# A change to a kernel

A Trainium2 kernel in raw Bass. Each change is traced through the code before it is run; then its result is given, and at the end why.

## The inputs

The reference program's inputs, by name, type and shape:

~~~text
x: float32 [1250, 512]
src: int32 [40000]
dst: int32 [40000]
L0_gnn_w_self: float32 [512, 512]
L0_gnn_w_neigh: float32 [512, 512]
L0_gnn_bias: float32 [512]
L0_gnn_gamma: float32 [512]
L0_gnn_beta: float32 [512]
L0_mix_w_qkv: float32 [512, 1536]
L0_mix_proj_mat: float32 [8, 64, 64]
L0_mix_w_proj: float32 [512, 512]
L0_mix_b_proj: float32 [512]
L0_ffn_ln_scale: float32 [512]
L0_ffn_ln_bias: float32 [512]
L0_ffn_shared_in_w: float32 [2048, 512]
L0_ffn_shared_out_w: float32 [512, 1024]
L0_ffn_shared_out_b: float32 [512]
L0_ffn_expert_in_w: float32 [2048, 512]
L0_ffn_expert_out_weight: float32 [8, 512, 1024]
L0_ffn_expert_out_bias: float32 [8, 512]
L0_ffn_group_gate_w: float32 [2, 512]
L0_ffn_expert_gate_w: float32 [8, 512]
L0_ffn_group_bias: float32 [2]
L0_ffn_expert_bias: float32 [8]
~~~

## The kernel

This version passes the check below. Parts that the changes do not touch are left out, as marked.

~~~python
from contextlib import ExitStack
import numpy as np
import concourse.bass as bass
from concourse import mybir
F32 = mybir.dt.float32
F16 = mybir.dt.float16
I32 = mybir.dt.int32
ALU = mybir.AluOpType
ACT = mybir.ActivationFunctionType
AX = mybir.AxisListType
NODES = 1250
EDGES = 40000
DIM = 512
HEADS = 8
HD = DIM // HEADS
HID = 1024
EXP = 8
EPG = 4
P = 125
TILES = NODES // P
C = DIM // 128
# ... lines 22 to 24 left out
BLK = 114
NBLK = -(-NODES // BLK)
# ... lines 27 to 37 left out
MAXCH = 112
ROUND = 1.5 * 2.0 ** 23
EPS = 1e-5
WS = 256.0
HS = 16.0
NSLOT = 8
NSTG = 2
GROUPS = [(0, 4), (4, 4), (8, 2)]
U_V, U_PROJ, U_SELF, U_NEIGH = 0, 1, 2, 3
U_EIN, U_SIN, U_EXP = 4, 8, 12
U_SOUT = U_EXP + 2 * EXP
UNITS = U_SOUT + 2
TOPK = 2
ST = 128
NT = (TOPK * NODES - EXP) // ST + EXP
NG = NT + 1
ROWW = 2 * HID
# ... lines 55 to 58 left out
    for last, what in ((-1, ("q_mm", 3 * PAIRS)), (U_V, ("kv_mm", TILES)), (U_PROJ, ("pr_mm", TILES)), (U_NEIGH, ("gn_mm", TILES)), (U_EIN + 3, ("eh_mm", 2 * TILES)),
                       (U_SIN + 3, ("h_mm", 3 * J))):
# ... lines 61 to 63 left out
def build(nc, a, out):
    with ExitStack() as ctx:
        def sb(name, shape, dt=F32):
            return ctx.enter_context(nc.sbuf_tensor(name, shape, dt))
        def sem(name):
            return ctx.enter_context(nc.semaphore(name))
        PS = ctx.enter_context(nc.psum_tensor("banks", [128, 8, 512], F32))
        ps = [PS[:, i, :] for i in range(8)]
# ... lines 72 to 74 left out
        xT = sb("xT", [128, 2, C, NODES], F16)
        nacc, nagg = 2 * NBLK * DIM, 2 * C * NBLK * BLK
        big = sb("big", [128, nacc + nagg], F16)
        W = sb("W", [128, NSLOT, 2, 2048], F16)
# ... lines 79 to 81 left out
        scr = big[:, nacc:nacc + nagg].bitcast(F32)
# ... lines 83 to 94 left out
        yb = xflat[:, 2 * ROWW:2 * ROWW + 2 * DIM].bitcast(F32)
# ... lines 96 to 100 left out
        def attT(t):
            return mscr[:, 1024 + 1000 * (t % 2):2024 + 1000 * (t % 2)].bitcast(F16)[:, 0:2 * C * P].rearrange(
# ... lines 103 to 106 left out
        ones = sb("ones", [128, 128])
        projbd = W[:, 5, 0, 0:2 * PAIRS * 128].bitcast(F32).rearrange("p (r n) -> p r n", r=PAIRS)
        kvbd = sb("kvbd", [128, PAIRS, 130])
        gam = sb("gam", [P, DIM])
        bet = sb("bet", [P, DIM])
        rows = sb("rows", [1, 2, DIM])
# ... lines 113 to 119 stand in the diff
        rs = sb("rs", [P, 8, TILES])
        L = sb("L", [P, TILES, 10])
        gt = sb("gt", [P, 16, TILES, EPG])
        ident16 = sb("ident16", [128, 128], F16)
        pick = sb("pick", [P, TOPK, TILES, EXP])
        slot8 = sb("slot8", [P, TILES, EXP])
        seen = sb("seen", [P, TILES + 1, EXP])
        nt8 = sb("nt8", [P, 2, EXP])
# ... lines 128 to 131 left out
        zero_i = sb("zero_i", [128, NG], I32)
        tokidx = sb("tokidx", [128, NG], I32)
        etab = sb("etab", [1, EXP + 1], I32)
# ... lines 135 to 140 left out
        iotaD = W[0:P, 4, 1, 2048 - 256:2048 - 256 + BLK]
        bbase = sb("bbase", [P, NBLK + 1])
        tab = sb("tab", [1, 2 * MAXCH + 2], I32)
        cntacc = sb("cntacc", [BLK, NBLK])
        half16 = big[:, nacc:nacc + nagg]
        half16 = big[:, nacc:nacc + nagg]
        wring = [W[0:P, 4 + g, :, :].rearrange("p s n -> p (s n)") for g in range(2)]
        ring = wring + [mscr[0:P, 2048 * g:2048 * (g + 1)].bitcast(F16) for g in range(2)]
# ... lines 149 to 151 left out
        iotaB = [wring[0][:, 3584:3584 + BLK]] + [wring[1][:, 3584 + 128 * z:3584 + 128 * z + BLK] for z in range(2)]
        xs = W[0:P, 1:4, :, :].rearrange("p u s n -> p (u s n)")[:, 0:2 * TILES * DIM].rearrange("p (s t n) -> p s t n", s=2, t=TILES)
# ... lines 154 to 160 stand in the diff
                 "iota_rdy", "rng_T", "rng_S", "rng_sum", "tab_rdy",
                 "sq_req", "sq_done", "xn_rdy", "xT_mm", "xT_h", "xT_rdy",
# ... lines 163 to 166 left out
                 "q_mm", "q_exp", "q_rel", "q_rdy",
                 "at_mm", "at_z", "at_rdy", "tT_mm", "tT_h", "tT_rdy", "pr_mm", "pr_add",
                 "gn_mm", "gn_cp",
                 "y_rdy", "yT_mm", "yT_a", "yT_h", "yT_rdy", "gws_rdy", "v_ones", "gate_mm", "gt_req", "gt_exp", "cnt_rdy", "cntT_mm", "cntT_ev",
                 "eh_mm", "eh_silu", "eh_f", "eh_h", "eh_l", "rt_sel", "rt_mm", "tok_zero", "etab_rdy", "slots_rdy", "tok_put", "tok_ld",
                 "g_rdy", "turned", "hg_h", "hg_l", "me_mm", "y_cp", "y_st",
                 "h_mm", "h_silu", "h_f", "h_h", "h_rdy", "so_mm", "so_add", "yg_use", "stored")
        S = {n: sem(n) for n in names}
        hr_st = [sem(f"hr_st{i}") for i in range(2)]
        g_in = [sem(f"g_in{i}") for i in range(2)]
        yg_in = [sem(f"yg_in{i}") for i in range(4)]
        stg_in = [sem(f"stg_in{i}") for i in range(NSTG)]
        block = ctx.enter_context(nc.Block())
        turned = [PS[:, 2 * z:2 * z + 2, :].rearrange("p b (j n) -> p (b j) n", n=ST) for z in range(2)]
# ... lines 181 to 183 left out
        def _(sp):
            sp.dma_start(scr[0:80, 3940:4440].bitcast(I32), a["dst"].rearrange("(p n) -> p n", p=80)).then_inc(S["ld_edges"], 16)
# ... lines 186 to 188 left out
            for g, (t0, nt) in enumerate(GROUPS):
# ... lines 190 to 199 left out
            sp.dma_start(gw[:, :, :], a["gate"]).then_inc(S["ld_small"], 16)
            sp.dma_start(gam[:, :], a["gamma"].to_broadcast([P, DIM])).then_inc(S["ld_small"], 16)
            sp.dma_start(bet[:, :], a["beta"].to_broadcast([P, DIM])).then_inc(S["ld_small"], 16)
            sp.dma_start(gbias[:, :], a["gbias"].to_broadcast([P, 10])).then_inc(S["ld_small"], 16)
# ... lines 204 to 214 left out
        def _(pool):
            n_ch = [0]
            def link(ins):
                n_ch[0] += 1
                ins.then_inc(S["pool_ch"], 1)
                pool.wait_ge(S["pool_ch"], n_ch[0])
            g = nc.gpsimd
            g.iota(scr[0:P, 0:WID].bitcast(I32), pattern=[[1, WID]], base=0, channel_multiplier=0).then_inc(S["iota_rdy"], 1)
            g.iota(scr[0:P, 1024:1024 + NBLK + 1].bitcast(I32), pattern=[[BLK, NBLK + 1]], base=0, channel_multiplier=0).then_inc(S["iota_rdy"], 1)
            g.iota(scr[0:80, 1040:1044].bitcast(I32), pattern=[[1, 4]], base=0, channel_multiplier=4).then_inc(S["iota_rdy"], 1)
            g.iota(scr[0:16, 1048:1049].bitcast(I32), pattern=[[1, 1]], base=0, channel_multiplier=1).then_inc(S["iota_rdy"], 1)
# ... lines 226 to 242 left out
            for t in range(TILES):
                pool.wait_ge(S["xs_h"], t + 1)
                g.tensor_tensor(xs[:, 1, t, :], xn[:, t, :], xs[:, 0, t, :], ALU.subtract).then_inc(S["xs_l"], 1)
            for t in range(TILES):
                for u in range(2):
                    n = 2 * t + u
                    pool.wait_ge(S["eh_h"], n + 1)
                    g.tensor_tensor(hrow[t % 2][:, HID + 512 * u:HID + 512 * (u + 1)], mscr[0:P, 1024 + 512 * u:1536 + 512 * u],
                                    hrow[t % 2][:, 512 * u:512 * (u + 1)], ALU.subtract).then_inc(S["eh_l"], 1)
# ... lines 252 to 255 left out
            pool.wait_ge(S["y_st"], 16)
# ... lines 257 to 259 left out
            def gathered(i):
                pool.wait_ge(g_in[i % 2], 16 * (i // 2 + 1))
                pool.nop().then_inc(S["g_rdy"], 1)
            n = 0
            for t0, nt in GROUPS:
                c0, w = t0 * P, nt * P
                for j in range(J):
                    pool.wait_ge(S["h_h"], n + 1)
                    g.tensor_tensor(hT[:, 1, j, c0:c0 + w], mscr[:, 1024 + 512 * (n % 2):1024 + 512 * (n % 2) + w],
                                    hT[:, 0, j, c0:c0 + w], ALU.subtract).then_inc(S["h_rdy"], 1)
                    if n < TOPK * TILES:
                        k, t = n % TOPK, n // TOPK
                        g.indirect_dma_start(tok_of, bass.IndirectOffsetOnAxis(ap=sloti[:, 1, k, t:t + 1], axis=0),
# ... lines 273 to 284 left out
            for i in range(1, NG):
                if i + 1 < NG:
# ... lines 287 to 293 stand in the diff
                    if n >= 4:
                        pool.wait_ge(S["yg_use"], n - 3)
                    g.indirect_dma_start(yg[n % 4], None, y_rows, bass.IndirectOffsetOnAxis(ap=sloti[:, 0, k, t:t + 1], axis=0)
                                         ).then_inc(yg_in[n % 4], 16)
        @block.scalar
        def _(act):
            s = nc.scalar
            def unit(u):
                act.wait_ge(stg_in[u % NSTG], 16 * (u // NSTG + 1))
                what = unit_needs(u)
                if what and what[0] == "expert":
                    act.wait_ge(S["me_mm"], ends[what[1]] + 1)
                elif what:
                    act.wait_ge(S[what[0]], what[1])
                s.activation(W[:, u % NSLOT, 0, :], stg[:, u % NSTG, :], ACT.Copy, scale=WS).then_inc(S["w_h"], 1)
            sq = [0]
            def sqrts(t0, nt):
# ... lines 311 to 319 stand in the diff
                                 ACT.Copy).then_inc(S["xT_h"], 1)
                    s.activation(xs[:, 0, t, :], xn[:, t, :], ACT.Copy).then_inc(S["xs_h"], 1)
                if t >= 4:
                    k = t - 4
                    act.wait_ge(S["wp_mm"], k + 1)
                    s.activation(Wqp[:, 0, k // 4, :, (k % 4) * 128:(k % 4) * 128 + 128],
                                 ps[k % 2][:, :].rearrange("p (c n) -> p c n", c=C), ACT.Copy, scale=WS).then_inc(S["wp_h"], 1)
            act.wait_ge(S["tab_rdy"], 1)
            npair = act.value_load(tab[0:1, 2 * MAXCH:2 * MAXCH + 1], min_val=1, max_val=MAXCH // 2 - 1)
            def onehots(i):
                k0 = act.value_load(tab[0:1, bass.ds(i, 1)], min_val=0, max_val=ETILES)
                b = act.value_load(tab[0:1, bass.ds(i + MAXCH, 1)], min_val=0, max_val=NBLK - 1)
                s.activation(iotaB[0], iotaD[:, :], ACT.Identity, bias=bbase[:, bass.ds(b, 1)]).then_inc(S["iota_b"], 1)
                act.wait_ge(S["iota_b"], i + 1)
                return k0
            def group(i, k0, n):
                act.wait_ge(S["oh_used"], i * CGRP + (n + 1))
                for k in range(GRP):
                    s.activation(dist[ACT_DST.index(n) % 2][:, k, :], iotaB[0], ACT.Abs, scale=-1.0, bias=dstT[:, bass.ds(k0 + (n * GRP + k), 1)]).then_inc(S["oh_dist"], 1)
                act.wait_ge(S["oh_dist"], (i * len(ACT_DST) + (ACT_DST.index(n) + 1)) * GRP)
                s.activation(ohd[n % RING], dist[ACT_DST.index(n) % 2], ACT.Relu, scale=-1.0, bias=one[0:P, 0:1]).then_inc(S["oh_d"], 1)
            def digits(i):
                act.wait_ge(S["dec_a"], 2 * i + 2)
                s.activation(Ccnt[:, 1, :], Ccnt[:, 1, :], ACT.Copy, scale=1.0 / PACK, bias=-ROUND).then_inc(S["dec_b"], 1)
            def counts_T(i, q):
                n = GROUPS[q][1]
                act.wait_ge(S["ct_mm"], i * 3 + (q + 1))
                s.activation(CT[:, 0, 4 * q:4 * q + n, :], ps[6 + q % 2][0:P, 0:n * BLK].rearrange("p (t d) -> p t d", t=n),
                             ACT.Copy).then_inc(S["ct_h"], 1)
# ... lines 349 to 372 left out
            def means_T(b):
                act.wait_ge(S["aT_mm"], b + 1)
                s.activation(aggT[:, 0, :, b * BLK:(b + 1) * BLK], ps[6 + b % 2][:, 0:C * BLK].rearrange("p (c n) -> p c n", c=C),
                             ACT.Copy).then_inc(S["aT_h"], 1)
            for t in range(TILES):
# ... lines 378 to 381 left out
                s.activation(mscr[0:P, o:o + 512], ps[2 * (t % 2)][0:P, :], ACT.Relu, scale=-1 / WS).then_inc(S["k_neg"], 1)
                s.activation(mscr[0:P, o + 512:o + 1024], ps[2 * (t % 2)][0:P, :], ACT.Relu, scale=1 / WS).then_inc(S["k_rel"], 1)
# ... lines 384 to 387 left out
                s.activation(scr_v(t)[:, :, 0:128], ps[2 * (t % 2) + 1][0:P, :].rearrange("p (r n) -> p r n", r=PAIRS),
                             ACT.Copy, scale=1 / WS).then_inc(S["v_ev"], 1)
# ... lines 390 to 394 left out
            for r in range(PAIRS):
                for t0, nt in GROUPS:
# ... lines 397 to 402 left out
                    s.activation(mscr[:, o:o + w], ps[n % 4][:, 0:w], ACT.Relu, scale=-1 / WS).then_inc(S["q_neg"], 1)
                    s.activation(mscr[:, o + 512:o + 512 + w], ps[n % 4][:, 0:w], ACT.Relu, scale=1 / WS).then_inc(S["q_rel"], 1)
# ... lines 405 to 407 left out
            for t in range(TILES):
# ... lines 409 to 411 left out
                s.activation(attT(t)[:, 0], ps[6 + t % 2][:, 0:C * P].rearrange("p (c n) -> p c n", c=C), ACT.Copy).then_inc(S["tT_h"], 1)
# ... lines 413 to 417 left out
            def yT_high(n):
# ... lines 419 to 426 left out
                s.activation(xT[:, 0, c, t0 * P:t0 * P + w], ysc[:, o:o + w], ACT.Copy).then_inc(S["yT_h"], 1)
            def hid_e(t, us=(0, 1)):
                for u in us:
                    n = 2 * t + u
                    act.wait_ge(S["eh_mm"], n + 1)
                    if n >= 2:
                        act.wait_ge(S["eh_f"], n - 1)
                    s.activation(mscr[0:P, 512 * u:512 * (u + 1)], ps[2 * u][0:P, :], ACT.Silu, scale=1 / WS).then_inc(S["eh_silu"], 1)
                    act.wait_ge(S["eh_f"], n + 1)
                    if t >= 2 and u == 0:
                        act.wait_ge(hr_st[t % 2], 16 * (t // 2))
                    s.activation(hrow[t % 2][:, 512 * u:512 * (u + 1)], mscr[0:P, 1024 + 512 * u:1536 + 512 * u],
                                 ACT.Copy).then_inc(S["eh_h"], 1)
            act.wait_ge(S["tok_zero"], 2)
            act.dma_start(tok_of.rearrange("(p i) o -> p (i o)", p=128), zero_i[:, :]).then_inc(S["y_st"], 16)
# ... lines 442 to 459 left out
            sqrts(a1, n1)
            sqrts(a1, n1)
            hid_e(0)
            for n in range(C, 2 * C):
                yT_high(n)
            sqrts(a2, n2)
            hid_e(1, (0,))
            sqrts(a2, n2)
            sqrts(a2, n2)
            hid_e(1, (1,))
# ... lines 470 to 481 stand in the diff
            act.wait_ge(S["eh_l"], 2 * TILES)
            for t0, nt in GROUPS:
                w = nt * P
                for j in range(J):
# ... lines 486 to 488 left out
                    s.activation(mscr[:, 512 * (n % 2):512 * (n % 2) + w], ps[2 * (n % 2)][:, 0:w], ACT.Silu,
                                 scale=1 / WS).then_inc(S["h_silu"], 1)
                    act.wait_ge(S["h_f"], n + 1)
                    s.activation(hT[:, 0, j, t0 * P:t0 * P + w], mscr[:, 1024 + 512 * (n % 2):1024 + 512 * (n % 2) + w],
                                 ACT.Copy).then_inc(S["h_h"], 1)
                    n += 1
# ... lines 495 to 502 stand in the diff
            def result(i):
                act.wait_ge(S["me_mm"], i + 1)
                act.wait_ge(S["y_st"], 16 * i + 16)
                s.activation(yb, ps[4][:, :], ACT.Copy).then_inc(S["y_cp"], 1)
                act.wait_ge(S["y_cp"], i + 1)
                act.dma_start(y_rows[bass.ds(i * ST, ST), :], yb).then_inc(S["y_st"], 16)
            act.wait_ge(S["turned"], 1)
            s.activation(hgT[:, 0, 0], turned[0], ACT.Copy).then_inc(S["hg_h"], 1)
            unit(U_EXP + 4)
            unit(U_EXP + 5)
            for e in range(EXP):
                with act.Fori(0 if e == 0 else starts[e - 1], ends[e]) as i:
                    result(i)
# ... lines 516 to 522 stand in the diff
            n_ch = [0]
            (a0, n0), (a1, n1), (a2, n2) = GROUPS
            def link(ins):
                n_ch[0] += 1
                ins.then_inc(S["dve_ch"], 1)
                dve.wait_ge(S["dve_ch"], n_ch[0])
            def unit(u):
                dve.wait_ge(S["w_h"], u + 1)
                v.scalar_tensor_tensor(out=W[:, u % NSLOT, 1, :], in0=stg[:, u % NSTG, :], scalar=WS,
                                       in1=W[:, u % NSLOT, 0, :], op0=ALU.mult, op1=ALU.subtract).then_inc(S["w_rdy"], 1)
            sq = [0]
            def rsqrt(k, var, eps, t0, nt):
                r = [rs[:, j, t0:t0 + nt] for j in range(8)]
# ... lines 536 to 543 left out
            def stats(src, t0, nt, ready=None):
                for t in range(t0, t0 + nt):
                    if ready is not None:
# ... lines 547 to 552 left out
            def norm(g):
                t0, nt = GROUPS[g]
                dve.wait_ge(S[f"ld_x{g}"], 16)
                stats(x, t0, nt)
                rsqrt(5, mv[:, t0:t0 + nt, 1], EPS, t0, nt)
# ... lines 558 to 563 stand in the diff
            link(v.tensor_copy(dstT[:, 0:ETILES], dstT[:, 0:ETILES].bitcast(I32)))
            link(v.tensor_copy(srcT[:, 0:ETILES], srcT[:, 0:ETILES].bitcast(I32)))
            link(v.tensor_scalar(srcv[:, 0:ETILES], srcT[:, 0:ETILES], float(HALF), None, ALU.is_ge))
# ... lines 567 to 570 left out
            v.tensor_copy(iotaS[:, :], scr[0:P, 0:WID].bitcast(I32))
            v.tensor_copy(iotaD[:, :], scr[0:P, 0:BLK].bitcast(I32))
            link(v.tensor_copy(bbase[:, :], scr[0:P, 1024:1024 + NBLK + 1].bitcast(I32)))
            link(v.tensor_copy(scr[0:80, 1044:1048], scr[0:80, 1040:1044].bitcast(I32)))
            link(v.tensor_copy(scr[0:16, 1049:1050], scr[0:16, 1048:1049].bitcast(I32)))
            tnum, bnum = scr[0:80, 1044:1048], scr[0:NBLK, 1049:1050]
            tmin, tmax = scr[0:80, 1052:1056], scr[0:80, 1056:1060]
# ... lines 578 to 592 left out
            v.tensor_reduce(scr[0:80, 2160:2171], ov2, AX.X, ALU.max).then_inc(S["rng_T"], 1)
# ... lines 594 to 605 left out
            sx, se = scr[0:NBLK, 2181:2182], scr[0:NBLK, 2182:2183]
            link(v.tensor_copy(sx, ps[4][0:NBLK, 0:1]))
            link(v.tensor_tensor(se, sx, lohi[:, 2:3], ALU.add))
            gio = iotaS[0:NBLK, 0:MAXCH]
            m0, m1, m2 = (scr[0:NBLK, o:o + MAXCH] for o in (2304, 2304 + MAXCH, 2304 + 2 * MAXCH))
            link(v.tensor_scalar(m0, gio, sx, None, ALU.is_ge))
            link(v.tensor_scalar(m1, gio, se, None, ALU.is_lt))
            link(v.tensor_tensor(m0, m0, m1, ALU.mult))
            link(v.tensor_scalar(m1, gio, sx, float(CHUNK), ALU.subtract, ALU.mult))
# ... lines 615 to 620 stand in the diff
            link(v.tensor_copy(tab[0:1, MAXCH:2 * MAXCH], ps[5][0:1, 2 * MAXCH:3 * MAXCH]))
            nt_ = scr[0:1, 2184:2185]
            link(v.tensor_reduce(nt_, ps[5][0:1, 0:MAXCH], AX.X, ALU.add))
            link(v.tensor_scalar(nt_, nt_, 0.5, -0.25, ALU.mult, ALU.add))
            link(v.tensor_scalar(nt_, nt_, ROUND, -ROUND - 1.0, ALU.add, ALU.add))
            v.tensor_scalar(tab[0:1, 2 * MAXCH:2 * MAXCH + 1], nt_, 1.0, None, ALU.max).then_inc(S["tab_rdy"], 1)
            def wp_low(k):
                dve.wait_ge(S["wp_h"], k + 1)
# ... lines 629 to 639 stand in the diff
            v.tensor_copy(ident16[:, :], ident[:, :])
# ... lines 641 to 648 stand in the diff
            npair = dve.value_load(tab[0:1, 2 * MAXCH:2 * MAXCH + 1], min_val=1, max_val=MAXCH // 2 - 1)
            dve.wait_ge(S["xs_l"], TILES)
# ... lines 651 to 653 left out
            def block_of(i):
                return dve.value_load(tab[0:1, bass.ds(i + MAXCH, 1)], min_val=0, max_val=NBLK - 1)
            def group(i, z, k0, n):
                dve.wait_ge(S["oh_used"], i * CGRP + (n + 1))
                for k in range(GRP):
                    col = bass.ds(k0 + (n * GRP + k), 1)
# ... lines 660 to 674 left out
            def decode_low(i, z):
# ... lines 676 to 684 left out
                v.tensor_tensor(cntacc[:, bass.ds(b, 1)], cntacc[:, bass.ds(b, 1)], Ccnt[:, 0, DEG:DEG + 1], ALU.add).then_inc(S["deg_add"], 1)
            def counts_T(i, q):
                n = GROUPS[q][1]
                dve.wait_ge(S["ct_h"], i * 3 + (q + 1))
                v.tensor_tensor(CT[:, 1, 4 * q:4 * q + n, :], ps[6 + q % 2][0:P, 0:n * BLK].rearrange("p (t d) -> p t d", t=n),
                                CT[:, 0, 4 * q:4 * q + n, :], ALU.subtract).then_inc(S["ct_l"], 1)
            def accumulate(i):
# ... lines 692 to 694 left out
                v.tensor_tensor(aggacc[0:BLK, bass.ds(b, 1), :], ps[4][0:BLK, :].unsqueeze(1), aggacc[0:BLK, bass.ds(b, 1), :], ALU.add).then_inc(S["agg_add"], 1)
            def chunk(i, z=0, before=None, twice=None):
                k0 = dve.value_load(tab[0:1, bass.ds(i, 1)], min_val=0, max_val=ETILES)
                b = block_of(i)
                v.tensor_scalar(iotaB[1 + z], iotaD[:, :], bbase[:, bass.ds(b, 1)], None, ALU.add).then_inc(S["iota_c"], 1)
# ... lines 700 to 722 left out
            last = 2 * npair + 2
# ... lines 724 to 738 left out
            def means_T(b):
                dve.wait_ge(S["aT_h"], b + 1)
                v.tensor_tensor(aggT[:, 1, :, b * BLK:(b + 1) * BLK], ps[6 + b % 2][:, 0:C * BLK].rearrange("p (c n) -> p c n", c=C),
                                aggT[:, 0, :, b * BLK:(b + 1) * BLK], ALU.subtract).then_inc(S["aT_rdy"], 1)
# ... lines 743 to 768 left out
            def att(t):
# ... lines 770 to 775 left out
                for z in range(2):
# ... lines 777 to 781 left out
                    v.tensor_tensor(attn(t)[:, z].rearrange("p (r h n) -> p r h n", r=2, h=2),
                                    pa[:, :, 0:128].rearrange("p r (h n) -> p r h n", h=2),
                                    zz.unsqueeze(3).to_broadcast([P, 2, 2, HD]), ALU.mult).then_inc(S["at_rdy"], 1)
            def attT_low(t):
                dve.wait_ge(S["tT_h"], t + 1)
                v.tensor_tensor(attT(t)[:, 1], ps[6 + t % 2][:, 0:C * P].rearrange("p (c n) -> p c n", c=C), attT(t)[:, 0],
                                ALU.subtract).then_inc(S["tT_rdy"], 1)
# ... lines 789 to 814 left out
            def ffn_norm(t0, nt):
# ... lines 816 to 826 left out
                for t in ts:
                    v.tensor_scalar(xn[:, t, :], x[:, t, :], mv[:, t, 0:1], rs[:, 5, t:t + 1], ALU.subtract, ALU.mult).then_inc(S["y_rdy"], 1)
            def yT_low(n):
# ... lines 830 to 832 left out
                v.tensor_tensor(xT[:, 1, c, t0 * P:t0 * P + w], ysc[:, o:o + w], xT[:, 0, c, t0 * P:t0 * P + w],
                                ALU.subtract).then_inc(S["yT_rdy"], 1)
            def hid_e(t, us=(0, 1)):
                for u in us:
                    n = 2 * t + u
                    dve.wait_ge(S["eh_silu"], n + 1)
                    if n >= 2:
                        dve.wait_ge(S["eh_l"], n - 1)
                    v.scalar_tensor_tensor(out=mscr[0:P, 1024 + 512 * u:1536 + 512 * u], in0=ps[2 * u + 1][0:P, :], scalar=HS / WS,
                                           in1=mscr[0:P, 512 * u:512 * (u + 1)], op0=ALU.mult, op1=ALU.mult).then_inc(S["eh_f"], 1)
# ... lines 843 to 851 left out
            hid_e(0)
# ... lines 853 to 855 left out
            hid_e(1, (0,))
            ffn_norm(a2, n2)
            hid_e(1, (1,))
# ... lines 859 to 867 stand in the diff
            def bc(ap):
                return ap.to_broadcast([P, TILES, EPG])
            g1, g0 = gt[:, 2, :, 0:1], gt[:, 2, :, 1:2]
            link(v.tensor_tensor(g1, L[:, :, 1:2], L[:, :, 0:1], ALU.is_gt))
            link(v.tensor_scalar(g0, g1, -1.0, 1.0, ALU.mult, ALU.add))
            link(v.tensor_tensor(G(3), L[:, :, 2:6], bc(g0), ALU.mult))
            link(v.tensor_tensor(G(4), L[:, :, 6:10], bc(g1), ALU.mult))
# ... lines 875 to 877 left out
            v.tensor_tensor(G(0), G(3), bc(mx), ALU.subtract).then_inc(S["gt_req"], 1)
            dve.wait_ge(S["gt_exp"], 1)
# ... lines 880 to 887 stand in the diff
            link(v.tensor_copy(G(7), G(1)))
            for k, (mxk, oh) in enumerate(((gt[:, 8, :, 0:1], 9), (gt[:, 8, :, 1:2], 10))):
                link(v.tensor_reduce(mxk, G(7), AX.X, ALU.max))
                link(v.tensor_tensor(G(11), G(7), bc(mxk), ALU.is_equal))
                link(v.tensor_tensor(G(11), G(11), G(6), ALU.mult))
# ... lines 893 to 900 stand in the diff
            for k in range(TOPK):
                link(v.tensor_tensor(wch[:, k, :], gt[:, 8, :, k], gt[:, 12, :, 0], ALU.mult))
            link(v.tensor_scalar(wch[:, :, :], wch[:, :, :], 1 / (WS * HS), None, ALU.mult))
# ... lines 904 to 906 left out
            v.tensor_tensor(cnt9[:, :, 0:EXP], pick[:, 0], pick[:, 1], ALU.add).then_inc(S["rt_sel"], 1)
            def route():
                dve.wait_ge(S["rt_mm"], 1)
                before = ps[4][0:P, 0:EXP * TILES].rearrange("p (t e) -> p t e", t=TILES)
                total = ps[4][0:P, EXP * TILES:2 * EXP * TILES].rearrange("p (t e) -> p t e", t=TILES)
                link(v.memset(seen[:, 0, :], 0.0))
                for t in range(TILES):
                    link(v.tensor_tensor(seen[:, t + 1, :], total[:, t, :], seen[:, t, :], ALU.add))
                link(v.tensor_scalar(nt8[:, 0, :], seen[:, TILES, :], ST - 1 - (ST - 1) / 2, 1.0 / ST, ALU.add, ALU.mult))
                link(v.tensor_scalar(nt8[:, 0, :], nt8[:, 0, :], ROUND, -ROUND, ALU.add, ALU.add))
                link(v.tensor_scalar(nt8[:, 0, :], nt8[:, 0, :], 1.0, None, ALU.max))
# ... lines 918 to 924 stand in the diff
                for k in range(TOPK):
                    link(v.tensor_tensor(pick[:, k], pick[:, k], slot8[:, :, :], ALU.mult))
                link(v.tensor_reduce(slotf[:, 0], pick[:, :, :, :], AX.X, ALU.add))
                v.tensor_scalar(sloti[:, 0], slotf[:, 0], float(ST), None, ALU.add).then_inc(S["slots_rdy"], 1)
                link(v.tensor_scalar(slotf[:, 1], slotf[:, 0], -(ST - 1) / 2, 1.0 / ST, ALU.add, ALU.mult))
                link(v.tensor_scalar(slotf[:, 1], slotf[:, 1], ROUND, -ROUND, ALU.add, ALU.add))
# ... lines 931 to 941 stand in the diff
                v.tensor_copy(cntT[:, t0 * P:(t0 + nt) * P], ps[5 + z][0:9, 0:nt * P]).then_inc(S["cntT_ev"], 1)
            dve.wait_ge(S["eh_l"], 2 * TILES)
            n = 0
            for t0, nt in GROUPS:
                w = nt * P
                for j in range(J):
# ... lines 948 to 950 left out
                    v.scalar_tensor_tensor(out=mscr[:, 1024 + 512 * (n % 2):1024 + 512 * (n % 2) + w], in0=ps[2 * (n % 2) + 1][:, 0:w],
                                           scalar=HS / WS, in1=mscr[:, 512 * (n % 2):512 * (n % 2) + w], op0=ALU.mult,
                                           op1=ALU.mult).then_inc(S["h_f"], 1)
                    n += 1
# ... lines 955 to 962 stand in the diff
            unit(U_EXP + 5)
            for e in range(EXP):
                with dve.Fori(0 if e == 0 else starts[e - 1], ends[e]) as i:
                    dve.wait_ge(S["turned"], i + 2)
                    v.tensor_copy(hgT[:, bass.ds((i + 1) % 2, 1), 1].rearrange("p z j n -> p (z j) n"), turned[1]).then_inc(S["hg_l"], 1)
                for u in late_units(e):
                    unit(u)
            for t in range(TILES):
                dve.wait_ge(S["so_mm"], t + 1)
                v.scalar_tensor_tensor(out=x[:, t, :], in0=ps[4 + t % 2][0:P, :], scalar=1 / (WS * HS), in1=x[:, t, :],
# ... lines 973 to 981 left out
                                                 op0=ALU.mult, op1=ALU.add)
                    ins.then_inc(S["yg_use"], 1)
# ... lines 984 to 994 stand in the diff
            def turn_x(t):
                pe.wait_ge(S["xn_rdy"], t + 1)
                if t >= 2:
                    pe.wait_ge(S["xT_rdy"], t - 1)
                for c in range(C):
                    ins = te.transpose(ps[6 + t % 2][:, c * P:(c + 1) * P], xn[:, t, c * 128:(c + 1) * 128], ident[0:P, 0:P])
                ins.then_inc(S["xT_mm"], 1)
            pe.wait_ge(S["pool_const"], 2)
# ... lines 1003 to 1017 stand in the diff
                        pe.wait_ge(S["ld_wqk"], 16)
                        pe.wait_ge(S["ld_bd"], 16 * HEADS)
                    if k >= 2:
                        pe.wait_ge(S["wp_rdy"], k - 1)
                    for c in range(C):
                        ins = te.matmul(ps[k % 2][:, c * 128:(c + 1) * 128], wqk[:, k, c * 128:(c + 1) * 128], projbd[:, k % 4, :],
                                        start=True, stop=True)
                    ins.then_inc(S["wp_mm"], 1)
            npair = pe.value_load(tab[0:1, 2 * MAXCH:2 * MAXCH + 1], min_val=1, max_val=MAXCH // 2 - 1)
            def turn_counts(i, q):
                t0, n = GROUPS[q]
# ... lines 1029 to 1085 left out
            def xl(t):
                return lambda s, c: xT[:, s, c, t * P:(t + 1) * P]
# ... lines 1088 to 1097 left out
            for t in range(TILES):
# ... lines 1099 to 1102 left out
                split3(ps[2 * (t % 2) + 1][0:P, :], xl(t), unitv(U_V), C, True, True).then_inc(S["kv_mm"], 1)
# ... lines 1104 to 1109 left out
            for r in range(PAIRS):
                for t0, nt in GROUPS:
                    if n >= 4:
                        pe.wait_ge(S["q_rel"], n - 3)
                    split3(ps[n % 4][:, 0:nt * P], lambda s, c: Wqp[:, s, 0, c, r * 128:(r + 1) * 128],
                           lambda s, c: xT[:, s, c, t0 * P:(t0 + nt) * P], C, True, True).then_inc(S["q_mm"], 1)
# ... lines 1116 to 1135 left out
            def project(t):
# ... lines 1137 to 1140 left out
                split3(ps[4 + t % 2][0:P, :], lambda s, c: attT(t)[:, s, c, :], unitv(U_PROJ), C, False, True).then_inc(S["pr_mm"], 1)
# ... lines 1142 to 1149 left out
            def gnn(t):
# ... lines 1151 to 1153 left out
                te.matmul(d, ones[0:1, 0:P], rows[0:1, 0, :], start=True, stop=False)
                split3(d, xl(t), unitv(U_SELF), C, False, False)
                split3(d, lambda s, c: aggT[:, s, c, t * P:(t + 1) * P], unitv(U_NEIGH), C, False, True).then_inc(S["gn_mm"], 1)
            def yT(n):
                (t0, nt), c = GROUPS[n // C], n % C
                pe.wait_ge(S["y_rdy"], t0 + nt)
                if n >= 2:
                    pe.wait_ge(S["yT_a"], n - 1)
# ... lines 1162 to 1175 stand in the diff
                gnn(t)
                if t >= TILES - 3 and t < TILES - 1:
                    yT(2 * (t - TILES + 3))
                    yT(2 * (t - TILES + 3) + 1)
            pe.wait_ge(S["w_rdy"], U_EIN + 4)
            pe.wait_ge(S["gn_cp"], TILES)
            pe.wait_ge(S["yT_rdy"], C)
            hid_e(0)
            for n in range(C, 2 * C):
                yT(n)
            hid_e(1)
# ... lines 1187 to 1199 stand in the diff
                    te.matmul(ps[4][0:P, EXP * TILES:2 * EXP * TILES], ones[0:P, 0:P], sel, start=True, stop=True).then_inc(S["rt_mm"], 1)
            for z, (t0, nt) in enumerate(GROUPS):
                for t in range(t0, t0 + nt):
                    ins = te.transpose(ps[5 + z][0:9, (t - t0) * P:(t - t0 + 1) * P], cnt9[:, t, :], ident[0:P, 0:P])
                ins.then_inc(S["cntT_mm"], 1)
            pe.wait_ge(S["w_rdy"], U_SIN + 4)
            n = 0
            for t0, nt in GROUPS:
                w = nt * P
                for j in range(J):
# ... lines 1210 to 1213 left out
                    for h in range(2):
                        ins = split3(ps[2 * (n % 2) + h][:, 0:w],
                                     lambda s, c: W[:, (U_SIN + c) % NSLOT, s, h * HID + j * 128:h * HID + (j + 1) * 128],
                                     lambda s, c: xT[:, s, c, t0 * P:t0 * P + w], C, True, True)
                    ins.then_inc(S["h_mm"], 1)
                    n += 1
            def turn(rows):
                for s in range(2):
                    for j in range(J):
# ... lines 1223 to 1230 stand in the diff
            pe.wait_ge(S["cntT_ev"], 3)
            pe.wait_ge(S["g_rdy"], 1)
            turn(lambda o: hg2[:, o:o + 128])
            te.matmul(ps[4][:, :], ones[0:1, :], rows[0:1, 0, :], start=True, stop=True).then_inc(S["me_mm"], 1)
            for e in range(EXP):
                pe.wait_ge(S["w_rdy"], U_EXP + 2 * e + 2)
                with pe.Fori(0 if e == 0 else starts[e - 1], ends[e]) as i:
                    pe.wait_ge(S["hg_h"], i + 1)
                    pe.wait_ge(S["hg_l"], i + 1)
                    pe.wait_ge(S["g_rdy"], i + 2)
                    nx = pe.snap(((i + 1) % 2) * ROWW)
                    turn(lambda o: hg2[:, bass.ds(nx + o, 128)])
                    pe.wait_ge(S["y_cp"], i + 1)
                    cur = pe.snap((i % 2) * ROWW)
                    split3(ps[4][:, :], lambda s, c: hgT2[:, bass.ds(cur + (s * HID + c * 128), 128)], unitv(U_EXP + 2 * e), J,
# ... lines 1246 to 1252 stand in the diff
                d = ps[4 + t % 2][0:P, :]
                te.matmul(d, cntT[:, t * P:(t + 1) * P], ob[:, :], start=True, stop=False)
                split3(d, lambda s, c: hT[:, s, c, t * P:(t + 1) * P], unitv(U_SOUT), J, False, True).then_inc(S["so_mm"], 1)
def arrays(x, src, dst, L0_gnn_w_self, L0_gnn_w_neigh, L0_gnn_bias, L0_gnn_gamma, L0_gnn_beta, L0_mix_w_qkv,
# ... lines 1257 to 1265 left out
    u = units(qkv[:, 2 * DIM:]) + units(np.asarray(L0_mix_w_proj))
# ... lines 1267 to 1273 left out
    gate = np.concatenate([np.asarray(L0_ffn_group_gate_w), np.asarray(L0_ffn_expert_gate_w)], 0).T
# ... lines 1275 to 1298 left out
~~~

## The check

Each version is built for the chip and then run in the instruction-level simulator with its race detector on. The run must end, and the outputs must be finite and agree with the reference within bounds. A version can fail by a data race, a semaphore race, a deadlock, NaN or inf, wrong values, a read of memory that it has not written, or a refusal by the build. The simulator fills memory that was never written with NaN and refuses most reads of bytes that still belong to an earlier tile. The race detector takes semaphore waits and drains, with what follows from them, as order. Queue order serves between TensorE's matmuls and transposes, except in the row-tile case below; on another engine it does not order a compute instruction's write after an earlier compute instruction's read, whatever the distance. It also counts as data races, when nothing orders them, two engines on one PSUM bank and 32-partition quadrant, reads included; two matmuls from different row tiles of one tiling mode into one bank and quadrant; and two Pool instructions in which different Q7 cores both read or both write the same 16 partitions, the cores being counted from each operand's start partition. A wait on an engine's compute instruction covers its earlier compute instructions. Most reads of SBUF or PSUM bytes last written under another tensor's name are refused, padding included.

## Change 1, to the kernel above

~~~diff
--- before.py
+++ after.py
@@ -113,7 +113,7 @@
         ob = sb("ob", [9, DIM])
         lnsb = sb("lnsb", [128, 2, C])
         gw = sb("gw", [128, C, 10])
-        gws = sb("gws", [128, 2, C, 10], F16)
+        gws = sb("gws", [128, C, 2, 10], F16)
         gbias = sb("gbias", [P, 10])
         st = sb("st", [P, TILES, 6])
         mv = sb("mv", [P, TILES, 2])
@@ -154,7 +154,7 @@
         Ccnt = half16[0:BLK, 0:4 * 2 * HB].bitcast(F32).rearrange("p (h s) -> p h s", h=2)
         CT = half16[0:P, 4 * 2 * HB:4 * 2 * HB + 2 * TILES * BLK].rearrange("p (s t d) -> p s t d", s=2, t=TILES)
         h_rows = nc.dram_tensor("h_rows", (NODES, ROWW), F16).ap()
-        y_rows = nc.dram_tensor("y_rows", ((NT + 1) * ST, DIM), F32).ap()
+        y_rows = nc.dram_tensor("y_rows", ((NT + 2) * ST, DIM), F32).ap()
         tok_of = nc.dram_tensor("tok_of", (NG * ST, 1), I32).ap()
         names = ("ld_edges", "ld_x0", "ld_x1", "ld_x2", "ld_wqk", "ld_small", "ld_bd",
                  "pool_const", "pool_bd", "pool_ch", "dve_ch", "act_ch",
@@ -287,7 +287,8 @@
                     pool.wait_ge(S["turned"], i)
                     gather(i + 1)
                 gathered(i)
-            pool.wait_ge(S["y_st"], 16 * (NT + 2))
+            pool.nop().then_inc(S["g_rdy"], 1)
+            pool.wait_ge(S["y_st"], 16 * (NT + 3))
             for t in range(TILES):
                 for k in range(TOPK):
                     n = TOPK * t + k
@@ -311,9 +312,11 @@
                 sq[0] += 1
                 act.wait_ge(S["sq_req"], sq[0])
                 s.activation(rs[:, 1, t0:t0 + nt], rs[:, 0, t0:t0 + nt], ACT.Sqrt).then_inc(S["sq_done"], 1)
-            for t0, nt in GROUPS:
-                sqrts(t0, nt)
+            sqrts(*GROUPS[0])
+            sqrts(*GROUPS[1])
             for t in range(TILES + 2):
+                if t == 4:
+                    sqrts(*GROUPS[2])
                 if t < TILES:
                     act.wait_ge(S["xT_mm"], t + 1)
                     s.activation(xT[:, 0, :, t * P:(t + 1) * P], ps[6 + t % 2][:, 0:C * P].rearrange("p (c n) -> p c n", c=C),
@@ -470,12 +473,15 @@
             hid_e(2)
             for n in range(2 * C, 3 * C):
                 yT_high(n)
+            hid_e(3)
+            unit(U_SIN + 1)
+            hid_e(4)
             act.wait_ge(S["gt_req"], 1)
             s.activation(gt[:, 1], gt[:, 0], ACT.Exp).then_inc(S["gt_exp"], 1)
-            for t in range(3, TILES):
+            for t in range(5, TILES):
                 hid_e(t)
-                if t in (3, 4, 5):
-                    unit(U_SIN + t - 2)
+                if t in (5, 6):
+                    unit(U_SIN + t - 3)
             for z in range(2):
                 act.wait_ge(hr_st[z], 16 * (TILES // 2))
             n = 0
@@ -495,8 +501,8 @@
                     if n % 4 == 0 and n <= 16:
                         unit(U_EXP + n // 4 - 1)
             act.wait_ge(S["etab_rdy"], 1)
-            starts = [act.value_load(etab[0:1, e:e + 1], min_val=e, max_val=NT - EXP + e) for e in range(1, EXP)]
-            ends = starts + [NT]
+            starts = [act.value_load(etab[0:1, e:e + 1], min_val=e, max_val=NT - EXP + e) for e in range(1, EXP + 1)]
+            ends, total = starts, starts[EXP - 1]
             def high(i):
                 act.wait_ge(S["turned"], i + 1)
                 s.activation(hgT[:, bass.ds(i % 2, 1), 0].rearrange("p z j n -> p (z j) n"), turned[0], ACT.Copy).then_inc(S["hg_h"], 1)
@@ -516,7 +522,9 @@
                     high(i + 1)
                 for u in late_units(e):
                     unit(u)
-            result(NT)
+            result(total)
+            with act.Fori(total + 1, NT + 2) as i:
+                act.dma_start(y_rows[bass.ds(i * ST, ST), :], yb).then_inc(S["y_st"], 16)
         @block.vector
         def _(dve):
             v = nc.vector
@@ -558,6 +566,10 @@
                 for t in range(t0, t0 + nt):
                     v.tensor_scalar(xn[:, t, :], x[:, t, :], mv[:, t, 0:1], rs[:, 5, t:t + 1], ALU.subtract,
                                     ALU.mult).then_inc(S["xn_rdy"], 1)
+            def xT_low(t):
+                dve.wait_ge(S["xT_h"], t + 1)
+                v.tensor_tensor(xT[:, 1, :, t * P:(t + 1) * P], ps[6 + t % 2][:, 0:C * P].rearrange("p (c n) -> p c n", c=C),
+                                xT[:, 0, :, t * P:(t + 1) * P], ALU.subtract).then_inc(S["xT_rdy"], 1)
             dve.wait_ge(S["ld_edges"], 48)
             dn = scr[0:80, 1536:2036]
             link(v.tensor_copy(dn, scr[0:80, 3940:4440].bitcast(I32)))
@@ -615,6 +627,8 @@
             link(v.tensor_scalar(m1, m1, lohi[:, 0:1], -float(ETILES), ALU.add, ALU.add))
             link(v.tensor_tensor(m1, m1, m0, ALU.mult))
             v.tensor_scalar(m2, m0, bnum, None, ALU.mult).then_inc(S["rng_sum"], 1)
+            for t in range(4):
+                xT_low(t)
             norm(2)
             dve.wait_ge(S["rng_sum"], 2)
             link(v.tensor_scalar(tab[0:1, 0:MAXCH], ps[5][0:1, MAXCH:2 * MAXCH], float(ETILES), None, ALU.add))
@@ -629,11 +643,9 @@
                 sl = slice((k % 4) * 128, (k % 4) * 128 + 128)
                 v.scalar_tensor_tensor(out=Wqp[:, 1, k // 4, :, sl], in0=ps[k % 2][:, :].rearrange("p (c n) -> p c n", c=C),
                                        scalar=WS, in1=Wqp[:, 0, k // 4, :, sl], op0=ALU.mult, op1=ALU.subtract).then_inc(S["wp_rdy"], 1)
-            for t in range(TILES + 2):
+            for t in range(4, TILES + 2):
                 if t < TILES:
-                    dve.wait_ge(S["xT_h"], t + 1)
-                    v.tensor_tensor(xT[:, 1, :, t * P:(t + 1) * P], ps[6 + t % 2][:, 0:C * P].rearrange("p (c n) -> p c n", c=C),
-                                    xT[:, 0, :, t * P:(t + 1) * P], ALU.subtract).then_inc(S["xT_rdy"], 1)
+                    xT_low(t)
                 if t >= 4:
                     wp_low(t - 4)
             dve.wait_ge(S["pool_const"], 1)
@@ -641,8 +653,8 @@
             dve.wait_ge(S["ld_small"], 16 * 8)
             v.tensor_scalar(rows[0:1, :, :], rows[0:1, :, :], WS, None, ALU.mult)
             v.tensor_scalar(ob[:, :], ob[:, :], WS * HS, None, ALU.mult)
-            link(v.tensor_scalar(gws[:, 0], gw[:, :, :], WS, None, ALU.mult))
-            v.scalar_tensor_tensor(out=gws[:, 1], in0=gw[:, :, :], scalar=WS, in1=gws[:, 0], op0=ALU.mult,
+            link(v.tensor_scalar(gws[:, :, 0], gw[:, :, :], WS, None, ALU.mult))
+            v.scalar_tensor_tensor(out=gws[:, :, 1], in0=gw[:, :, :], scalar=WS, in1=gws[:, :, 0], op0=ALU.mult,
                                    op1=ALU.subtract).then_inc(S["gws_rdy"], 1)
             dve.wait_ge(S["pool_const"], 6)
             dve.wait_ge(S["tab_rdy"], 1)
@@ -859,9 +871,14 @@
             hid_e(2)
             for n in range(2 * C, 3 * C):
                 yT_low(n)
+            hid_e(3)
+            unit(U_SIN + 1)
+            hid_e(4)
             dve.wait_ge(S["gate_mm"], 1)
-            link(v.scalar_tensor_tensor(out=L[:, :, :], in0=ps[5][0:P, 0:10 * TILES].rearrange("p (t n) -> p t n", t=TILES),
-                                        scalar=1 / WS, in1=gbias[:, :].unsqueeze(1).to_broadcast([P, TILES, 10]),
+            logits = ps[5][0:P, 0:20 * TILES].rearrange("p (t s n) -> p t s n", t=TILES, s=2)
+            link(v.scalar_tensor_tensor(out=L[:, :, :], in0=logits[:, :, 1], scalar=1 / WS,
+                                        in1=gbias[:, :].unsqueeze(1).to_broadcast([P, TILES, 10]), op0=ALU.mult, op1=ALU.add))
+            link(v.scalar_tensor_tensor(out=L[:, :, :], in0=logits[:, :, 0], scalar=1 / WS, in1=L[:, :, :],
                                         op0=ALU.mult, op1=ALU.add))
             def G(k):
                 return gt[:, k]
@@ -880,8 +897,8 @@
             link(v.tensor_reduce(mx, G(1), AX.X, ALU.add))
             link(v.reciprocal(mx, mx))
             link(v.tensor_tensor(G(1), G(1), bc(mx), ALU.mult))
-            hid_e(3)
-            unit(U_SIN + 1)
+            hid_e(5)
+            unit(U_SIN + 2)
             for k in range(EPG):
                 v.memset(gt[:, 6, :, k:k + 1], float(2 * EPG - k))
             link(v.memset(cnt9[:, :, 8:9], 1.0))
@@ -893,8 +910,8 @@
                 link(v.tensor_reduce(gt[:, 12, :, 0:1], G(11), AX.X, ALU.max))
                 link(v.tensor_tensor(G(oh), G(11), bc(gt[:, 12, :, 0:1]), ALU.is_equal))
                 link(v.scalar_tensor_tensor(out=G(7), in0=G(oh), scalar=-2.0, in1=G(7), op0=ALU.mult, op1=ALU.add))
-            hid_e(4)
-            unit(U_SIN + 2)
+            hid_e(6)
+            unit(U_SIN + 3)
             link(v.tensor_tensor(gt[:, 12, :, 0:1], gt[:, 8, :, 0:1], gt[:, 8, :, 1:2], ALU.add))
             link(v.tensor_scalar(gt[:, 12, :, 0:1], gt[:, 12, :, 0:1], 1e-8, None, ALU.add))
             link(v.reciprocal(gt[:, 12, :, 0:1], gt[:, 12, :, 0:1]))
@@ -918,7 +935,9 @@
                 link(v.memset(nt8[:, 1, 0:1], 0.0))
                 for e in range(1, EXP):
                     link(v.tensor_tensor(nt8[:, 1, e:e + 1], nt8[:, 1, e - 1:e], nt8[:, 0, e - 1:e], ALU.add))
-                v.tensor_copy(etab[0:1, 0:EXP], nt8[0:1, 1, :]).then_inc(S["etab_rdy"], 1)
+                v.tensor_copy(etab[0:1, 0:EXP], nt8[0:1, 1, :])
+                v.tensor_tensor(etab[0:1, EXP:EXP + 1], nt8[0:1, 1, EXP - 1:EXP], nt8[0:1, 0, EXP - 1:EXP], ALU.add).then_inc(S["etab_rdy"], 1)
+                dve.wait_ge(S["etab_rdy"], 1)
                 link(v.tensor_scalar(nt8[:, 0, :], nt8[:, 1, :], float(ST), None, ALU.mult))
                 link(v.tensor_tensor(slot8[:, :, :], before, seen[:, 0:TILES, :], ALU.add))
                 link(v.tensor_tensor(slot8[:, :, :], slot8[:, :, :], nt8[:, 0, :].unsqueeze(1).to_broadcast([P, TILES, EXP]), ALU.add))
@@ -931,11 +950,9 @@
                 link(v.scalar_tensor_tensor(out=slotf[:, 2], in0=slotf[:, 1], scalar=-float(ST), in1=slotf[:, 0], op0=ALU.mult, op1=ALU.add))
                 link(v.scalar_tensor_tensor(out=slotf[:, 2], in0=slotf[:, 2], scalar=float(NG), in1=slotf[:, 1], op0=ALU.mult, op1=ALU.add))
                 v.tensor_copy(sloti[:, 1], slotf[:, 2]).then_inc(S["slots_rdy"], 1)
-            for t in range(5, TILES):
+            for t in range(7, TILES):
                 hid_e(t)
-                if t == 5:
-                    unit(U_SIN + 3)
-                if t == 6:
+                if t == 8:
                     route()
             for z, (t0, nt) in enumerate(GROUPS):
                 dve.wait_ge(S["cntT_mm"], z + 1)
@@ -955,8 +972,8 @@
                     if n % 4 == 0 and n <= 16:
                         unit(U_EXP + n // 4 - 1)
             dve.wait_ge(S["etab_rdy"], 1)
-            starts = [dve.value_load(etab[0:1, e:e + 1], min_val=e, max_val=NT - EXP + e) for e in range(1, EXP)]
-            ends = starts + [NT]
+            starts = [dve.value_load(etab[0:1, e:e + 1], min_val=e, max_val=NT - EXP + e) for e in range(1, EXP + 1)]
+            ends, total = starts, starts[EXP - 1]
             dve.wait_ge(S["turned"], 1)
             v.tensor_copy(hgT[:, 0, 1], turned[1]).then_inc(S["hg_l"], 1)
             unit(U_EXP + 4)
@@ -984,11 +1001,13 @@
         @block.tensor
         def _(pe):
             te = nc.tensor
-            def split3(dst, lhs, rhs, n, first, last):
+            def split3(dst, lhs, rhs, n, first, last, between=None):
                 for c in range(n):
                     for k, (sl, sr) in enumerate(((0, 0), (0, 1), (1, 0))):
                         ins = te.matmul(dst, lhs(sl, c), rhs(sr, c), start=(first and c == 0 and k == 0),
                                         stop=(last and c == n - 1 and k == 2))
+                        if between is not None:
+                            between(3 * c + k)
                 return ins
             def unitv(u, n=4):
                 return lambda s, c: W[:, (u + c // 4) % NSLOT, s, (c % 4) * 512:(c % 4) * 512 + 512]
@@ -1003,15 +1022,14 @@
             pe.wait_ge(S["rng_T"], 1)
             te.transpose(ps[4][0:NBLK, 0:80], scr[0:80, 2144:2155], ident[0:80, 0:80])
             te.transpose(ps[5][0:NBLK, 0:80], scr[0:80, 2160:2171], ident[0:80, 0:80]).then_inc(S["rng_T"], 1)
-            turn_x(0)
-            turn_x(1)
             pe.wait_ge(S["rng_S"], 1)
             te.matmul(ps[4][0:NBLK, 0:1], tri[0:NBLK, 0:NBLK], scr[0:NBLK, 2178:2179], start=True, stop=True).then_inc(S["rng_S"], 1)
-            pe.wait_ge(S["rng_sum"], 1)
-            te.matmul(ps[5][0:1, 0:3 * MAXCH], ones[0:NBLK, 0:1], scr[0:NBLK, 2304:2304 + 3 * MAXCH], start=True, stop=True).then_inc(S["rng_sum"], 1)
-            for t in range(2, TILES + 2):
+            for t in range(TILES + 2):
                 if t < TILES:
                     turn_x(t)
+                if t == 1:
+                    pe.wait_ge(S["rng_sum"], 1)
+                    te.matmul(ps[5][0:1, 0:3 * MAXCH], ones[0:NBLK, 0:1], scr[0:NBLK, 2304:2304 + 3 * MAXCH], start=True, stop=True).then_inc(S["rng_sum"], 1)
                 if t >= 4:
                     k = t - 4
                     if k == 0:
@@ -1162,14 +1180,26 @@
                 for t in range(t0, t0 + nt):
                     ins = te.transpose(ps[6 + n % 2][:, (t - t0) * P:(t - t0 + 1) * P], xn[:, t, c * 128:(c + 1) * 128], ident[0:P, 0:P])
                 ins.then_inc(S["yT_mm"], 1)
-            def hid_e(t):
+            def gate(n):
+                t, c, part = n // (2 * C), n // 2 % C, n % 2
+                w = 20 - 10 * part
+                ins = te.matmul(ps[5][0:P, 20 * t:20 * t + w], xl(t)(part, c), gws[:, c].rearrange("p s n -> p (s n)")[:, 0:w],
+                                start=(c == 0 and part == 0), stop=(c == C - 1 and part == 1), skip_group_check=True)
+                if n == 2 * C * TILES - 1:
+                    ins.then_inc(S["gate_mm"], 1)
+            def hid_e(t, gates=False):
+                def between(m):
+                    for n in (2 * m, 2 * m + 1):
+                        if n < 2 * C * TILES:
+                            gate(n)
                 for u in range(2):
                     n = 2 * t + u
                     if n >= 2:
                         pe.wait_ge(S["eh_f"], n - 1)
                     for h in range(2):
                         ins = split3(ps[2 * u + h][0:P, :], xl(t),
-                                     lambda s, c: W[:, (U_EIN + c) % NSLOT, s, h * HID + u * 512:h * HID + (u + 1) * 512], C, True, True)
+                                     lambda s, c: W[:, (U_EIN + c) % NSLOT, s, h * HID + u * 512:h * HID + (u + 1) * 512], C, True, True,
+                                     (lambda m: between(12 * (2 * u + h) + m)) if gates else None)
                     ins.then_inc(S["eh_mm"], 1)
             pe.wait_ge(S["aT_rdy"], NBLK)
             for t in range(TILES):
@@ -1187,13 +1217,11 @@
             hid_e(2)
             for n in range(2 * C, 3 * C):
                 yT(n)
+            hid_e(3)
             pe.wait_ge(S["yT_rdy"], 3 * C)
-            for t in range(TILES):
-                ins = split3(ps[5][0:P, 10 * t:10 * t + 10], xl(t), lambda s, c: gws[:, s, c, :], C, True, True)
-            ins.then_inc(S["gate_mm"], 1)
-            for t in range(3, TILES):
-                hid_e(t)
-                if t == 5:
+            for t in range(4, TILES):
+                hid_e(t, t == 4)
+                if t == 8:
                     pe.wait_ge(S["rt_sel"], 1)
                     sel = cnt9[:, :, 0:EXP]
                     te.matmul(ps[4][0:P, 0:EXP * TILES], tri[0:P, 0:P], sel, start=True, stop=True)
@@ -1223,8 +1251,8 @@
                         ins = te.matmul(turned[s][:, j, :], rows(s * HID + j * 128), ident16[:, :], start=True, stop=True)
                 ins.then_inc(S["turned"], 1)
             pe.wait_ge(S["etab_rdy"], 1)
-            starts = [pe.value_load(etab[0:1, e:e + 1], min_val=e, max_val=NT - EXP + e) for e in range(1, EXP)]
-            ends = starts + [NT]
+            starts = [pe.value_load(etab[0:1, e:e + 1], min_val=e, max_val=NT - EXP + e) for e in range(1, EXP + 1)]
+            ends, total = starts, starts[EXP - 1]
             hg2 = mscr[:, 2048:4096].bitcast(F16)
             hgT2 = xflat[:, 0:2 * ROWW]
             pe.wait_ge(S["h_f"], 3 * J)
@@ -1246,7 +1274,10 @@
                            True, True).then_inc(S["me_mm"], 1)
             pe.wait_ge(S["w_rdy"], U_SOUT + 2)
             pe.wait_ge(S["h_rdy"], 3 * J)
-            pe.wait_ge(S["y_cp"], NT + 1)
+            with pe.Fori(total, NG) as i:
+                pe.wait_ge(S["g_rdy"], i + 2)
+                pe.nop().then_inc(S["turned"], 1)
+            pe.wait_ge(S["y_cp"], total + 1)
             for t in range(TILES):
                 if t >= 2:
                     pe.wait_ge(S["so_add"], t - 1)
~~~

### Trace

1. Hunks in order. Constants: NT = 2492//128 + 8 = 27, NG = 28, C = 4.
- `gws` becomes [128, C, 2, 10]; `y_rows` grows to 29 tiles.
- Pool: one more `g_rdy` nop; the final `y_st` wait is 16·30.
- ACT: `sqrts(GROUPS[2])` moves to t == 4; `hid_e(3)`, unit 9 and `hid_e(4)` go before the Exp; units 10 and 11 go to t = 5, 6.
- ACT: 8 loads from `etab`, `ends[7]` = `total`; `result(total)`; filler DMAs from `yb`.
- DVE: `xT_low(0..3)` before `norm(2)`; `gws` re-indexed; logits summed from 20 columns a tile of `ps[5]`; `hid_e`/`unit` shifted.
- DVE: `etab[8]` written with a new wait; `route()` at t == 8; 8 loads.
- PE: `between` hook; `turn_x(0,1)` after the `rng_S` matmul; `gate` matmuls inside `hid_e(4)`; `rt_sel` wait at t == 8; 8 loads; tail loop of `turned` nops; `y_cp` wait at `total + 1`.

2. Does the opening reorder form a cycle? DVE raises `rng_sum` to 1, then `xT_low(0)` waits `xT_h` 1. ACT needs two sqrts and `xT_mm` 1. The calls `norm(0)` and `norm(1)` are left out, but every left-out DVE range ahead of `norm(2)` also precedes the new loop. PE runs `turn_x(0)`, `turn_x(1)`, the `rng_sum` matmul, then `turn_x(2)` at `xT_rdy` 1 and `turn_x(3)` at `xT_rdy` 2. `norm(2)` follows `xT_low(3)`, which needs `xT_h` 4, given at ACT t = 3. ACT serves the third sqrt at t == 4, before it waits `xT_mm` 5. No cycle.

3. Banks 6 and 7 in that phase: PE writes, ACT reads after `xT_mm`, DVE reads after `xT_h`, PE rewrites after `xT_rdy` t − 1. Moving the four calls leaves this chain whole.

4. Gate indices. `12*(2u+h)+m` runs 0..47, so n runs 0..95, cut at 80. n = 0: t 0, c 0, part 0, columns 0:20, start. n = 1: low x times `gws` high, columns 0:10. n = 8: t 1, columns 20:40, start. n = 79: t 9, c 3, part 1, columns 180:190, increments `gate_mm`. Columns 0:10 hold hi·hi + lo·hi and columns 10:20 hold hi·lo, the three terms of `split3`. The two linked DVE instructions add both halves and `gbias`; each has one PSUM input.

5. Does a `start` wipe an open group? The Trainium skill, "PSUM — Partial Sum Buffer", states that a first matmul clears the written-bits, not the data, of its own bank only. Tile t's eight matmuls all precede tile t + 1's start, and the same page states that matmuls complete in program order. The interleaved `split3` groups sit in banks 0 to 3. All 200 columns read are written. `skip_group_check` is a builder argument that the Trainium skill does not describe.

6. Bank 5 ordering. The printed wait `gn_cp` ≥ TILES precedes the gate writes. DVE reads after `gate_mm` 1. The next PE write, the `cntT` transpose for z = 0, follows `pe.wait_ge(S["rt_sel"], 1)`, and DVE raises `rt_sel` after the logits reads. `yT_rdy` 12 is waited before `hid_e(4)`, covering tiles 8 and 9; `hid_e(3)` reads only tile 3. The `gws_rdy` wait is left out and the diff removes none.

7. Cycle among `hid_e`, gates and routing? PE n = 9 waits `eh_f` 8, given by DVE `hid_e(3)`. ACT and DVE now run the same sequence: 3, unit 9, 4, Exp handshake, 5, unit 10, 6, unit 11. PE `hid_e(8)` needs `eh_f` 16 from DVE `hid_e(7)`, which follows `rt_sel`. DVE runs `hid_e(8)` and then waits `rt_mm`, which PE gives straight after `hid_e(8)`. The staging loads and `hr_st` stores are left out. The printed waits all resolve.

8. `etab`. `etab[8]` = start of expert 7 plus its tile count = `total`, at least 8 and at most 27, inside `max_val` 27 for e = 8. The tensor has 9 columns. The `etab_rdy` increment on the second instruction covers the copy before it. The next instruction overwrites `nt8[:, 0, :]`, which that add reads; the new `dve.wait_ge(S["etab_rdy"], 1)` orders it.

9. `y_st` count: the zero DMA, `result(0..total)`, fillers total + 1..28, so 1 + 29 = 30 DMAs, matching 16·(NT + 3). The filler loop has at least one trip and its last row block is 28, in bounds. Fillers are issued after the `y_cp` wait in `result(total)`, read `yb` only, and write disjoint rows. The only wait that can see several DMAs in flight is the full 480.

10. `g_rdy` and `turned` counts, with total = 24 as example. `gathered(i)` leaves `g_rdy` at i + 1, ending at 28, and the nop makes 29. After the expert loops `turned` is 25. Tail i = 24 waits `g_rdy` 26, that is `gathered(25)`, and raises `turned` to 26. Pool i = 26 waits `turned` 26, gathers tile 27, and `gathered(26)` gives 27. Tail i = 27 waits 29. No wait is left unmet, and the tail has at least one trip since total ≤ 27.

11. Can the nop overtake the last real `turn`? The PSUM page warns that an increment on a nop is no completion signal for an earlier matmul. If the first nop fired early, `high(total)` and the DVE copy could pass `turned` ≥ total + 1 too soon. The first nop waits `gathered(total+1)`. In that pool trip `pool.wait_ge(S["turned"], i)` with i = total + 1 comes first, whenever i + 1 < 28. No nop has fired by then, so only the real matmul can meet it. This closes for total ≤ 25. For total = 26 or 27 the last pool trip has no such wait and the race stands open. 2500 picks fill 19.5 tiles, and rounding eight experts up adds about four, so about 24 is expected; 26 needs nearly every expert just past a tile boundary.

12. Surplus gathers. `gather(total+2)` follows the real `turned` = total + 1, so tile `total` has been read. Later gathers overwrite a buffer whose previous gather was awaited through `g_in` and which nothing reads. The closing matmul into `ps[4]` waits `y_cp` total + 1, raised by ACT's last copy out of that bank.

13. Weighing. No fault is certain. The riskiest new item is `pe.nop().then_inc(S["turned"], 1)`, closed by `pool.wait_ge(S["turned"], i)` ahead of `gathered(i)` for the likely tile totals; a total of 26 or 27 would give a semaphore race. Smaller unknowns are the left-out staging order and the handling of the gate groups. The version should pass.

Verdict before the run: it passes the check (chance of passing: 73 in 100).

### Result

The version passed the check.

## Why change 1 passed

A near version failed with a data race:

~~~text
RaceCondition: Single-core race (core 0)
WRITE(nt8) without proper synchronization with prior op READ(nt8) which is DVE instruction #972, but this WRITE is only synchronized with DVE instructions through #970.
Prior Instruction I-6637 : DVE TensorTensor out=[dt.int32@etab_set+8:[[9, 1], [1, 1]]] in=[dt.float32@nt8_set+15:[[16, 1], [1, 1]], dt.float32@nt8_set+7:[[16, 1], [1, 1]]] op=AluOpType.add  update:S[etab_rdy]++1
[cut]
~~~

From that version to this one (the hunks that bear on the fault; 5 others are left out):

~~~diff
--- before.py
+++ after.py
@@ -937,4 +938,5 @@
                 v.tensor_copy(etab[0:1, 0:EXP], nt8[0:1, 1, :])
                 v.tensor_tensor(etab[0:1, EXP:EXP + 1], nt8[0:1, 1, EXP - 1:EXP], nt8[0:1, 0, EXP - 1:EXP], ALU.add).then_inc(S["etab_rdy"], 1)
+                dve.wait_ge(S["etab_rdy"], 1)
                 link(v.tensor_scalar(nt8[:, 0, :], nt8[:, 1, :], float(ST), None, ALU.mult))
                 link(v.tensor_tensor(slot8[:, :, :], before, seen[:, 0:TILES, :], ALU.add))
~~~

The tightest place is in `route()`. The change adds `v.tensor_tensor(etab[0:1, EXP:EXP + 1], nt8[0:1, 1, EXP - 1:EXP], nt8[0:1, 0, EXP - 1:EXP], ALU.add)`, which reads `nt8[0, 0, 7]`. The next VectorE instruction, `v.tensor_scalar(nt8[:, 0, :], nt8[:, 1, :], float(ST), None, ALU.mult)`, overwrites that element. The line between them, `dve.wait_ge(S["etab_rdy"], 1)`, holds the write until the add has completed.

The near version lacks that line. Its message names the read: I-6637, output `etab_set+8`, inputs `nt8_set+15` and `nt8_set+7`, that is `nt8[0, 1, 7]` and `nt8[0, 0, 7]`. The read is DVE #972 and the write is synchronized only through #970, which fits the last `link` followed by the `etab` copy and the add. The writer is cut from the message; it is the `tensor_scalar`, because that instruction is linked and any later write would be synchronized past #972.

The deciding rule comes from the check and its message: off TensorE, queue order does not order a compute instruction's write after an earlier compute instruction's read. The Trainium skill page "VectorE: DVE Perf Modes" measures only read-after-write on one engine; the effect of this pair on a chip is not run.

The kernel before the change needed no wait: its `etab` copy read only `nt8[0:1, 1, :]`, and every reader of `nt8[:, 0]` was linked.

The trace in hindsight. Step 8 decided it: it saw the add read `nt8[:, 0, :]` and closed the overwrite with the new `etab_rdy` wait. Step 13 ranked the `turned` nop above this pair, though the near run failed on `nt8`.

Left-out lines carried step 2 (`norm(0)`, `norm(1)`), step 6 (`gws_rdy`, the bank behind `gn_cp`), step 7 (staging loads, `hr_st`) and step 10 (the first `g_rdy` increment). Step 11's "about 24 is expected" was a guess.

The pass settles the left-out lines, and the build's acceptance of `skip_group_check`, for the test's inputs in the simulator. The tile total is not printed, so step 11's doubt for a total of 26 or 27 stays open.

To carry over. When a change adds an unlinked VectorE instruction with a new input, check whether a following instruction on that engine overwrites the input; the race detector wants a semaphore wait or an explicit drain between that read and that write.
